# Hand-over of the shared weight buffers from the attention projections to W1 in the last batch on the Pool queue

A Trainium2 kernel in raw Bass, reviewed for correctness before it was run.

## The reference

~~~python
import numpy as np
import jax
import jax.numpy as jnp
def _softmax(x, axis=-1):
    return jax.nn.softmax(x, axis=axis)
def _gelu(x):
    return jax.nn.gelu(x, approximate=True)
def _silu(x):
    return jax.nn.silu(x)
def _sigmoid(x):
    return jax.nn.sigmoid(x)
def _layernorm(x, axis=-1, eps=1e-05):
    m = jnp.mean(x, axis=axis, keepdims=True)
    v = jnp.var(x, axis=axis, keepdims=True)
    return (x - m) / jnp.sqrt(v + eps)
def _scatter_add(tgt, idx, src, axis=0):
    return tgt.at[idx].add(src)
def _segment_sum(src, seg, n):
    return jax.ops.segment_sum(src, seg, n)
kernel_name = 'mk_adj_resnorm_d1_adj_r2_423bc6'
def setup_inputs(seed: int=0):
    np.random.seed(seed)
    _w = jnp.asarray
    def _rec_inputs():
        import jax
        import jax.numpy as jnp
        _gk = jax.random.key(seed)
        x = -0.0001538 + 1 * jax.random.normal(jax.random.fold_in(_gk, 1), (16, 512, 384), jnp.float32)
        _a = jax.random.bernoulli(jax.random.fold_in(_gk, 2), 0.0078125, (16, 512, 512))
        _a = jnp.logical_or(_a, jnp.swapaxes(_a, -1, -2))
        _a = jnp.logical_or(_a, jnp.eye(512, dtype=bool))
        _af = _a.astype(jnp.float32)
        _af = _af * jax.random.uniform(jax.random.fold_in(_gk, 3), (16, 512, 512), jnp.float32, 0.05, 5.06092)
        adj = _af
        return (x, adj)
    x, adj = _rec_inputs()
    def _L0_gnn_setup():
        import jax, jax.numpy as jnp
        import numpy as np
        D_MODEL = 384
        NHEADS = 8
        D_FF = 1536
        B, N = (8, 512)
        EPS = 1e-06
        def _rmsnorm(x, alpha, gamma):
            x = x * jax.lax.rsqrt(jnp.mean(x * x, axis=-1, keepdims=True) + EPS)
            return alpha * x + gamma
        key = jax.random.key(seed)
        ks = jax.random.split(key, 10)
        d, f = (D_MODEL, D_FF)
        s = 1.0 / np.sqrt(d)
        inp = {'x': jax.random.normal(ks[0], (B, N, d), dtype=jnp.float32), 'attn_bias': jax.random.normal(ks[1], (B, N, N), dtype=jnp.float32), 'wq': jax.random.normal(ks[2], (d, d), dtype=jnp.float32) * s, 'bq': jnp.zeros((d,), jnp.float32), 'wk': jax.random.normal(ks[3], (d, d), dtype=jnp.float32) * s, 'bk': jnp.zeros((d,), jnp.float32), 'wv': jax.random.normal(ks[4], (d, d), dtype=jnp.float32) * s, 'bv': jnp.zeros((d,), jnp.float32), 'wo': jax.random.normal(ks[5], (d, d), dtype=jnp.float32) * s, 'bo': jnp.zeros((d,), jnp.float32), 'w1': jax.random.normal(ks[6], (d, f), dtype=jnp.float32) * s, 'b1': jnp.zeros((f,), jnp.float32), 'w2': jax.random.normal(ks[7], (f, d), dtype=jnp.float32) * (1.0 / np.sqrt(f)), 'b2': jnp.zeros((d,), jnp.float32), 'alpha1': jnp.ones((d,), jnp.float32), 'gamma1': jnp.ones((d,), jnp.float32), 'alpha2': jnp.ones((d,), jnp.float32), 'gamma2': jnp.ones((d,), jnp.float32)}
        return inp
    _L0_gnn_all = _L0_gnn_setup()
    _L0_gnn_in = {k: v for k, v in _L0_gnn_all.items() if k in ('wq', 'bq', 'wk', 'bk', 'wv', 'bv', 'wo', 'bo', 'w1', 'b1', 'w2', 'b2', 'alpha1', 'gamma1', 'alpha2', 'gamma2')}
    del _L0_gnn_all
    return {'x': x, 'adj': adj, 'L0_gnn_wq': _L0_gnn_in['wq'], 'L0_gnn_bq': _L0_gnn_in['bq'], 'L0_gnn_wk': _L0_gnn_in['wk'], 'L0_gnn_bk': _L0_gnn_in['bk'], 'L0_gnn_wv': _L0_gnn_in['wv'], 'L0_gnn_bv': _L0_gnn_in['bv'], 'L0_gnn_wo': _L0_gnn_in['wo'], 'L0_gnn_bo': _L0_gnn_in['bo'], 'L0_gnn_w1': _L0_gnn_in['w1'], 'L0_gnn_b1': _L0_gnn_in['b1'], 'L0_gnn_w2': _L0_gnn_in['w2'], 'L0_gnn_b2': _L0_gnn_in['b2'], 'L0_gnn_alpha1': _L0_gnn_in['alpha1'], 'L0_gnn_gamma1': _L0_gnn_in['gamma1'], 'L0_gnn_alpha2': _L0_gnn_in['alpha2'], 'L0_gnn_gamma2': _L0_gnn_in['gamma2']}
def reference(x, adj, L0_gnn_wq, L0_gnn_bq, L0_gnn_wk, L0_gnn_bk, L0_gnn_wv, L0_gnn_bv, L0_gnn_wo, L0_gnn_bo, L0_gnn_w1, L0_gnn_b1, L0_gnn_w2, L0_gnn_b2, L0_gnn_alpha1, L0_gnn_gamma1, L0_gnn_alpha2, L0_gnn_gamma2):
    import jax
    import jax.numpy as jnp
    def _L0_gnn_ref(x, attn_bias, wq, bq, wk, bk, wv, bv, wo, bo, w1, b1, w2, b2, alpha1, gamma1, alpha2, gamma2):
        import jax, jax.numpy as jnp
        import numpy as np
        D_MODEL = 384
        NHEADS = 8
        D_FF = 1536
        B, N = (8, 512)
        EPS = 1e-06
        def _rmsnorm(x, alpha, gamma):
            x = x * jax.lax.rsqrt(jnp.mean(x * x, axis=-1, keepdims=True) + EPS)
            return alpha * x + gamma
        b, n, d = x.shape
        h = NHEADS
        dh = d // h
        scaling = dh ** (-0.5)
        def split_heads(t):
            return t.reshape(b, n, h, dh).transpose(0, 2, 1, 3)
        q = split_heads(x @ wq + bq)
        k = split_heads(x @ wk + bk)
        v = split_heads(x @ wv + bv)
        scores = jnp.einsum('bhqd,bhkd->bhqk', q, k) * scaling
        scores = scores + attn_bias[:, None, :, :]
        attn = jax.nn.softmax(scores, axis=-1)
        ctx = jnp.einsum('bhij,bhjd->bhid', attn, v)
        ctx = ctx.transpose(0, 2, 1, 3).reshape(b, n, d)
        attn_out = ctx @ wo + bo
        x = _rmsnorm(x + attn_out, alpha1, gamma1)
        ff = jax.nn.silu(x @ w1 + b1) @ w2 + b2
        x = _rmsnorm(x + ff, alpha2, gamma2)
        return x
    x = _layernorm(x + _L0_gnn_ref(x, adj, L0_gnn_wq, L0_gnn_bq, L0_gnn_wk, L0_gnn_bk, L0_gnn_wv, L0_gnn_bv, L0_gnn_wo, L0_gnn_bo, L0_gnn_w1, L0_gnn_b1, L0_gnn_w2, L0_gnn_b2, L0_gnn_alpha1, L0_gnn_gamma1, L0_gnn_alpha2, L0_gnn_gamma2), axis=-1)
    return x
_drawn_inputs = setup_inputs
def setup_inputs(seed=0):
    import zlib
    import numpy as np
    out = dict(_drawn_inputs(seed))
    spreads = {'L0_gnn_bq': (0.0, 0.8),
     'L0_gnn_bk': (0.0, 0.8),
     'L0_gnn_bv': (0.0, 0.1),
     'L0_gnn_bo': (0.0, 0.1),
     'L0_gnn_b1': (0.0, 0.34),
     'L0_gnn_b2': (0.0, 0.1),
     'L0_gnn_alpha1': (1.0, 0.2),
     'L0_gnn_gamma1': (1.0, 0.2),
     'L0_gnn_alpha2': (1.0, 0.2),
     'L0_gnn_gamma2': (1.0, 0.2)}
    factors = {}
    for name, (base, spread) in spreads.items():
        noise = np.random.default_rng([zlib.crc32(name.encode()), seed]).standard_normal(out[name].shape)
        drawn = base * np.exp(spread * noise) if base else spread * noise
        out[name] = jnp.asarray(drawn.astype(out[name].dtype))
    for name, factor in factors.items():
        out[name] = (out[name] * factor).astype(out[name].dtype)
    return out
~~~

## The kernel before

This version failed with a data race:

~~~text
RaceCondition: Single-core race (core 0)
WRITE(weights_hi) without proper synchronization with prior op READ(weights_hi) which is PE instruction #5212, but this WRITE is only synchronized with PE instructions through #5210.
Prior Instruction I-4860 :  PE Matmult out=[dt.float32@ps_g1_set:[[512, 128], [1, 512]]] in=[dt.float32r@in_lo_set:[[1536, 128], [1, 512]], dt.float32r@weights_hi_set+256:[[4608, 128], [1, 128]]] start_tensor_calc=False stop_tensor_calc=False tile_size=(128, 128) tile_position=(0, 0) 
Current Instruction I-1562 :  PL TensorCopy wait:S[w1_loaded0]>=16 out=[dt.float32r@weights_hi_set:[[4608, 128], [1, 768]]] in=[dt.float32@adj_first_set:[[2048, 128], [1, 768]]]  update:S[w1_hi_done]++1
~~~

Parts that the change does not touch are left out, as marked.

~~~python
from contextlib import ExitStack
import concourse.bass as bass
from concourse import mybir
FP32 = mybir.dt.float32
FP32R = mybir.dt.float32r
ALU = mybir.AluOpType
ACT = mybir.ActivationFunctionType
P = 128
B, N, D = 16, 512, 384
H = 8
DH = D // H
F = 1536
TT = N // P
KT = D // P
JT = F // P
LAST = B - 1
EPS_RMS = 1e-6
EPS_LN = 1e-5
BIG = 3.0e38
DMA = 16
def pieces_of_head(h, first=0, past=DH):
    out, f, end = [], h * DH + first, h * DH + past
# ... lines 23 to 30 left out
WIDE = 2 * DH + 32
TAIL = 32
TAIL_ROWS = DH - TAIL
GROUP = 32
OWN = 1
COPIED = (0, 2, 3)
COPIES = 2 * len(COPIED) + 1
HIGH, LOW = 0, 1
STACKS = {"q": [(HIGH, 0, 0, DH), (HIGH, DH, 0, DH), (LOW, 2 * DH, 0, TAIL), (LOW, None, TAIL, DH)],
# ... lines 40 to 51 left out
LO = 64
V_COLS = LO + DH
ROWS = 16
assert H * ROWS == P and DH == KT * ROWS and LO == DH + ROWS
CTX_PARTS = V_COLS // ROWS
CTX_LOADS = 4
def is_rest(t, h):
    return int(h != heads_of_tile(t)[0])
STACK_DMAS = {kind: [[sum(is_rest(t, s[0]) == rest for s in stacks_of(kind, t)) for rest in (0, 1)]
                     for t in range(KT)] for kind in "qk"}
PROLOGUE_USES = ["q0", "k0", "q1", "k1", "q2"]
VALUES = ["v0", "v1", "v2", "v3"]
WO_STEPS = ["q0", "k0", "q1", "k1"]
# ... lines 65 to 68 left out
PROJECTIONS = [f"{kind}{t}" for t in range(KT) for kind in "qk"]
SHARED_USES = ["pv7", "v0", "v1", "v2", "v3", "pv0", "k2", "pv1", "pv2", "q0", "k0", "pv3", "q1", "pv4", "k1", "pv5",
# ... lines 71 to 104 left out
class Shared:
    def __init__(self, nc, stack):
        def sb(name, shape, dt=FP32):
            return stack.enter_context(nc.sbuf_tensor(name, shape, dt))
        def sem(name):
            return stack.enter_context(nc.semaphore(name))
# ... lines 111 to 245 left out
def attention_phase(nc, shared, x, xT, adj, wq, bqT, wk, bkT, wv, bvT, wo, bo, w1, b1T, alpha1, gamma1,
                    ctx_dram):
    ctx = ExitStack()
    with ctx:
        def sb(name, shape, dt=FP32):
            return ctx.enter_context(nc.sbuf_tensor(name, shape, dt))
        def pb(name, shape):
            return ctx.enter_context(nc.psum_tensor(name, shape, FP32))
        def sem(name):
            return ctx.enter_context(nc.semaphore(name))
# ... lines 256 to 288 left out
        xT_split = sem("xT_split")
        proj_ready = sem("proj_ready")
        proj_hi = sem("proj_hi")
        proj_lo = sem("proj_lo")
# ... lines 293 to 327 left out
            return 2 * KT * b + proj_at(kind, t) + 1
        def tails_no(b, h):
            return COPIES * (H * b + h + 1)
        def tail(tile, g):
            return tile[g * GROUP:g * GROUP + TAIL_ROWS]
        def wait_stacked(eng, kind, t, rest, b, passed=None):
            n = DMA * STACK_DMAS[kind][t][rest] * (b + 1)
            if passed is None:
                wait_past(eng, stacked[kind][t][rest], n)
            else:
                wait_apart(eng, stacked[kind][t][rest], n, passed)
        block = ctx.enter_context(nc.Block())
        @block.sync
        def _(sp):
            def load_xT(b):
                sp.dma_start(xT_raw[:, :, :], xT[b].rearrange("(k p) n -> p k n", p=P)).then_inc(xT_loaded, DMA)
            def load_adj(tile, b, pair, loaded):
                rows = adj[b, 2 * pair * P:2 * (pair + 1) * P, :]
                sp.dma_start(tile, rows.rearrange("(t p) k -> p t k", p=P)).then_inc(loaded, DMA)
            def load_adj_first(b):
                for pair in range(2):
                    load_adj(adj_first[:, 2 * pair:2 * pair + 2, :], b, pair, adj_first_loaded[pair])
            def load_adj_pair(b, pair):
                wait_apart(sp, logits_ready, score_no(b - 1, H - 1, 2 * pair + 1), consts_loaded)
                load_adj(adj_s[:, 2 * pair:2 * pair + 2, :], b, pair, adj_loaded[pair])
            def stack_projection(b, kind, t, earlier, parts=(0, 1)):
                if not isinstance(earlier, int) or earlier >= 0:
                    wait_apart(sp, scores_ready, score_no(earlier, heads_of_tile(t)[-1], TT - 1), consts_loaded)
                wait_apart(sp, proj_lo, proj_no(b, kind, t), consts_loaded)
                sp.wait_ge(proj_hi, proj_no(b, kind, t))
                for h, part, row, src, n in stacks_of(kind, t):
                    if is_rest(t, h) not in parts:
                        continue
                    to = tail(tails, OWN)[:, h, :] if row is None else wide_of[kind][row:row + n, h, :]
                    sp.dma_start(to.bitcast(FP32), stage[kind][src:src + n, part, :].bitcast(FP32))\
                        .then_inc(stacked[kind][t][is_rest(t, h)], DMA)
            def load_w1(i):
                raw, src, _, _ = w1_part(i)
                sp.dma_start(raw, src).then_inc(w1_loaded[i], DMA)
            def load_ahead():
                for tile, vector in ((shared.bv_c, bvT), (shared.b1_c, b1T), (shared.bo_b, bo.partition_broadcast(P)),
                                     (shared.alpha1_b, alpha1.partition_broadcast(P)),
                                     (shared.gamma1_b, gamma1.partition_broadcast(P))):
                    sp.dma_start(tile[:, :], vector).then_inc(shared.consts_loaded, DMA)
            def load_first_context(i):
                parts = slice(2 * i, min(2 * i + 2, CTX_PARTS))
                sp.dma_start(shared.ctx_raw[:, parts, :], ctx_dram[0, :, parts, :]).then_inc(shared.ctx_loaded, DMA)
            def seam(h):
                if h == 0:
                    sp.wait_ge(logits_ready, score_no(LAST, 0, TT - 1))
                    for i in W1_ORDER[0:2]:
                        load_w1(i)
                if h in W1_AT:
                    sp.wait_ge(w1_lo_done, W1_AT[h] - 1)
                    load_w1(W1_ORDER[W1_AT[h]])
                if h == 6:
                    for par in range(2):
                        sp.wait_ge(ctx_stored[par], DMA * H)
                    sp.wait_ge(shared.ctx_split, KT)
                    shared.load_context(sp, ctx_dram, 1)
            def batch(b, first=False, last=False):
                last_but_one = isinstance(b, int) and b == LAST - 1
                last_but_two = isinstance(b, int) and b == LAST - 2
                def stack_next(kind, t):
                    if not last:
                        stack_projection(b + 1, kind, t, b)
                if last:
                    seam(0)
                stack_projection(b, "q", 2, b - 1)
                if not first and not last:
                    sp.wait_ge(xT_split, KT * (b + 1))
                    load_xT(b + 1)
                if not last:
                    wait_apart(sp, logits_ready, score_no(b, 0, TT - 1), consts_loaded)
                    load_adj_first(b + 1)
                stack_projection(b, "k", 2, b - 1)
                if first:
                    load_ahead()
                if last_but_two:
                    for par in range(2):
                        sp.wait_ge(ctx_stored[par], DMA * H // 2)
                    sp.wait_ge(wo_split, 1)
                    load_first_context(0)
                if last:
                    seam(2)
                if last:
                    seam(3)
                if last_but_two:
                    load_first_context(1)
                if last:
                    seam(4)
                stack_next("q", 0)
                if last_but_two:
                    load_first_context(2)
                stack_next("k", 0)
                if last_but_one:
                    sp.wait_ge(xT_split, KT * B)
                    shared.load_x1_rows(sp, x, 0)
                if last_but_two:
                    load_first_context(3)
                if last:
                    seam(5)
                stack_next("q", 1)
                if not last:
                    load_adj_pair(b + 1, 0)
                    load_adj_pair(b + 1, 1)
                else:
                    seam(6)
                stack_next("k", 1)
            wide = probs[:, :, :].rearrange("p a n -> p (a n)")
            for i, (n, w) in enumerate((("q", wq), ("k", wk), ("v", wv))):
                sp.dma_start(wide[:, i * KT * D:(i + 1) * KT * D].rearrange("p (k n) -> p k n", k=KT),
                             w.rearrange("(k p) n -> p k n", p=P)).then_inc(w_loaded[n], DMA)
                if n == "q":
                    load_xT(0)
                    sp.dma_start(bq_c[:, :], bqT).then_inc(consts_loaded, DMA)
                    sp.dma_start(bk_c[:, :], bkT).then_inc(consts_loaded, DMA)
            load_adj_first(0)
            def stack_pair(t):
                for parts in ((0,), (1,)):
                    for kind in "qk":
                        stack_projection(0, kind, t, -1, parts)
            stack_pair(0)
            for pair in range(2):
                load_adj(adj_s[:, 2 * pair:2 * pair + 2, :], 0, pair, adj_loaded[pair])
            stack_pair(1)
            sp.wait_ge(xT_split, KT)
            load_xT(1)
            sp.dma_start(wo_raw, wo.rearrange("(k p) d -> p k d", p=P)).then_inc(wo_loaded, DMA)
            batch(0, first=True)
            with sp.Fori(1, LAST - 2) as b:
                batch(b)
            batch(LAST - 2)
            batch(LAST - 1)
            batch(LAST, last=True)
        @block.gpsimd
        def _(pool):
            def xT_low(b, k):
                wait_apart(pool, xT_hi_done, KT * b + k + 1, consts_ready)
                pool.tensor_tensor(xT_lo[:, k, :], xT_raw[:, k, :], xT_hi[:, k, :].bitcast(FP32),
                                   ALU.subtract).then_inc(xT_split, 1)
            def xT_split_both(b, k):
                wait_apart(pool, xT_loaded, DMA * (b + 1), consts_ready)
                wait_past(pool, proj_ready, 2 * KT * b)
                pool.nop(nofuse=True)
                pool.tensor_copy(xT_hi[:, k, :], xT_raw[:, k, :]).then_inc(xT_hi_done, 1)
                xT_low(b, k)
            def copy_tails(b, h):
                t = pieces_of_head(h, TAIL, DH)[0][0]
                for kind in "qk":
                    wait_stacked(pool, kind, t, is_rest(t, h), b, consts_ready)
                n = tails_no(b, h) - COPIES + 1
                wait_past(pool, tails_copied, n - 1)
                pool.nop(nofuse=True)
                pool.tensor_copy(wide_of["k"][2 * DH:WIDE, h, :], wide_of["k"][0:TAIL, h, :]).then_inc(tails_copied, 1)
                for g in COPIED:
                    pool.wait_ge(tails_copied, n)
                    pool.nop(nofuse=True)
                    pool.tensor_copy(tail(tails, g)[:, h, :], wide_of["k"][TAIL:DH, h, :]).then_inc(tails_copied, 1)
                    pool.wait_ge(tails_copied, n + 1)
                    pool.nop(nofuse=True)
                    pool.tensor_copy(tail(q_tails, g)[:, h, :], tail(tails, OWN)[:, h, g * P:(g + 1) * P])\
                        .then_inc(tails_copied, 1)
                    n += 2
            def behind_tails(b, h):
                pool.wait_ge(tails_copied, tails_no(b, h))
            def split_w1(i):
                raw, _, hi, lo = w1_part(i)
                pool.wait_ge(w1_loaded[i], DMA)
                pool.tensor_copy(hi, raw).then_inc(w1_hi_done, 1)
                pool.wait_ge(w1_hi_done, W1_ORDER.index(i) + 1)
                pool.tensor_tensor(lo, raw, hi.bitcast(FP32), ALU.subtract).then_inc(w1_lo_done, 1)
            def split_wo():
                behind_tails(0, H - 1)
                pool.wait_ge(wo_loaded, DMA)
                pool.tensor_copy(shared.wo_hi[:, :, :], wo_raw).then_inc(wo_hi_done, 1)
                pool.wait_ge(wo_hi_done, 1)
                pool.tensor_tensor(shared.wo_lo[:, :, :], wo_raw, shared.wo_hi[:, :, :].bitcast(FP32), ALU.subtract)\
                    .then_inc(wo_split, 1)
                pool.wait_ge(wo_split, 1)
            def batch(b, first=False):
                behind_tails(b, H - 1 - len(tail_heads(KT - 1)))
                for k in range(KT):
                    xT_split_both(b + 1, k)
                pool.wait_ge(xT_split, KT * (b + 2))
                for h in tail_heads(KT - 1):
                    copy_tails(b, h)
                if first:
                    split_wo()
                for h in tail_heads(0):
                    copy_tails(b + 1, h)
                if isinstance(b, int) and b == LAST - 1:
                    behind_tails(LAST, tail_heads(0)[-1])
                    shared.divide_context(pool, 0)
                    pool.wait_ge(shared.consts_loaded, 5 * DMA)
                    shared.add_bo(pool, 0)
                    pool.wait_ge(shared.xbo_ready, TT)
                for h in tail_heads(1):
                    copy_tails(b + 1, h)
            def last_batch():
                split_w1(0)
                pool.wait_ge(w1_lo_done, 1)
                copy_tails(LAST, H - 3)
                behind_tails(LAST, H - 3)
                split_w1(3)
                pool.wait_ge(w1_lo_done, 2)
                copy_tails(LAST, H - 2)
                behind_tails(LAST, H - 2)
                split_w1(1)
                pool.wait_ge(w1_lo_done, 3)
                copy_tails(LAST, H - 1)
                behind_tails(LAST, H - 1)
                split_w1(2)
                shared.first_power(pool, 0, 0)
                split_w1(4)
                for t in range(1, TT):
                    shared.first_power(pool, 0, t)
                    shared.add_gamma(pool, 0, t - 1)
                shared.add_gamma(pool, 0, TT - 1)
                split_w1(5)
            pool.memset(v_s[:, :, :, DH:LO].bitcast(FP32), 1.0).then_inc(consts_ready, 1)
            pool.memset(shared.minus_half[:, :], -0.5).then_inc(consts_ready, 1)
            pool.memset(ident[:, :], 0.0).then_inc(consts_ready, 1)
            pool.wait_ge(consts_ready, 3)
            pool.affine_select(out=ident[:, :], in_=ident[:, :], compare_op=ALU.not_equal, fill=1.0,
                               base=0, pattern=[[-1, P]], channel_multiplier=1).then_inc(consts_ready, 1)
            for k in range(KT):
                xT_low(0, k)
            for t in range(KT - 1):
                for h in tail_heads(t):
                    copy_tails(0, h)
            batch(0, first=True)
            with pool.Fori(1, LAST - 1) as b:
                batch(b)
            batch(LAST - 1)
            behind_tails(LAST, H - 1 - len(tail_heads(KT - 1)))
            last_batch()
        @block.scalar
        def _(act):
            def project_hi(b, kind, t, bank):
                act.wait_ge(proj_ready, proj_no(b, kind, t))
                for rest in (0, 1):
                    if t > 0:
                        wait_stacked(act, kind, t - 1, rest, b)
                    else:
                        wait_stacked(act, kind, KT - 1, rest, b - 1)
                bias = bq_c if kind == "q" else bk_c
                nc.scalar.activation(stage[kind][:, 0, :], ps_g[bank][:, :], ACT.Identity,
                                     bias=bias[:, t:t + 1]).then_inc(proj_hi, 1)
            def xT_high(b, k):
                act.wait_ge(xT_loaded, DMA * (b + 1))
                wait_past(act, proj_ready, 2 * KT * b)
                nc.scalar.activation(xT_hi[:, k, :], xT_raw[:, k, :], ACT.Copy).then_inc(xT_hi_done, 1)
            def v_hi(b, kt):
                act.wait_ge(v_ready, TT * b + kt + 1)
                wait_past(act, pv_ready, H * b)
                nc.scalar.activation(v_s[:, kt, :, 0:DH],
                                     ps_g[shared_bank(f"v{kt}")][:, 0:D].rearrange("p (h d) -> p h d", h=H),
                                     ACT.Copy)\
                  .then_inc(v_hi_done, 1)
            def exponent(b, h, qt):
                at = ring(h, qt)
                wait_apart(act, logits_ready, score_no(b, h, qt), consts_ready)
                nc.scalar.activation(probs[:, at, :], probs[:, at, :], ACT.Exp, scale=-1.0,
                                     bias=neg_max[:, at:at + 1]).then_inc(exp_done, 1)
            def pT_high(b, h, qt):
                act.wait_ge(transposed, score_no(b, h, qt))
                wait_past(act, pv_ready, H * b + h - 1)
                nc.scalar.activation(pT_hi[:, h % 2, qt, :, :],
                                     ps_t[qt % 2][:, :].rearrange("p (k i) -> p k i", k=TT), ACT.Copy)\
                  .then_inc(pT_hi_done, 1)
            def stage_context(b, h):
                act.wait_ge(pv_ready, H * b + h + 1)
                wait_past(act, ctx_stored[h % 2], DMA * (H // 2 * b + h // 2))
                bank = shared_bank(f"pv{h}")
                nc.scalar.activation(ctx_stage[0:V_COLS, h % 2, :], ps_g[bank][0:V_COLS, :], ACT.Copy)\
                  .then_inc(ctx_staged, 1)
                shared.store_context(act, ctx_dram, b, h)
            def context(k):
                if k == 0:
                    act.wait_ge(shared.consts_loaded, 5 * DMA)
                    act.wait_ge(proj_ready, 2 * KT * B)
                shared.context_high(act, xT_hi, 0, k)
            def batch(b, first=False, last=False):
                def high(step):
                    if not left_out(step, b):
                        project_hi(batch_of(step, b), step[0], int(step[1]), shared_bank(step))
                def square(t):
                    if last:
                        shared.first_square(act, 0, t)
                pT_high(b, 0, 0)
                if not first:
                    stage_context(b - 1, 6)
                exponent(b, 1, 0)
                pT_high(b, 0, 1)
                if not first:
                    stage_context(b - 1, 7)
                pT_high(b, 0, 2)
                if not first:
                    v_hi(b, 0)
                pT_high(b, 0, 3)
                if not first:
                    v_hi(b, 1)
                exponent(b, 1, 1)
                pT_high(b, 1, 0)
                exponent(b, 1, 2)
                pT_high(b, 1, 1)
                if not first:
                    v_hi(b, 2)
                exponent(b, 1, 3)
                if not first:
                    v_hi(b, 3)
                else:
                    project_hi(0, "q", 2, shared_bank("q2", prologue=True))
                pT_high(b, 1, 2)
                pT_high(b, 1, 3)
                exponent(b, 2, 0)
                exponent(b, 2, 1)
                pT_high(b, 2, 0)
                exponent(b, 2, 2)
                exponent(b, 2, 3)
                high("k2")
                pT_high(b, 2, 1)
                stage_context(b, 0)
                pT_high(b, 2, 2)
                exponent(b, 3, 0)
                pT_high(b, 2, 3)
                exponent(b, 3, 1)
                exponent(b, 3, 2)
                exponent(b, 3, 3)
                if last:
                    context(0)
                    context(1)
                pT_high(b, 3, 0)
                pT_high(b, 3, 1)
                exponent(b, 4, 0)
                stage_context(b, 1)
                if last:
                    context(2)
                pT_high(b, 3, 2)
                exponent(b, 4, 1)
                pT_high(b, 3, 3)
                exponent(b, 4, 2)
                exponent(b, 4, 3)
                pT_high(b, 4, 0)
                stage_context(b, 2)
                high("q0")
                pT_high(b, 4, 1)
                pT_high(b, 4, 2)
                exponent(b, 5, 0)
                high("k0")
                pT_high(b, 4, 3)
                square(0)
                exponent(b, 5, 1)
                stage_context(b, 3)
                pT_high(b, 5, 0)
                exponent(b, 5, 2)
                pT_high(b, 5, 1)
                exponent(b, 5, 3)
                exponent(b, 6, 0)
                square(1)
                high("q1")
                pT_high(b, 5, 2)
                exponent(b, 6, 1)
                pT_high(b, 5, 3)
                exponent(b, 6, 2)
                stage_context(b, 4)
                exponent(b, 6, 3)
                pT_high(b, 6, 0)
                pT_high(b, 6, 1)
                square(2)
                exponent(b, 7, 0)
                pT_high(b, 6, 2)
                pT_high(b, 6, 3)
                exponent(b, 7, 1)
                high("k1")
                exponent(b, 7, 2)
                exponent(b, 7, 3)
                pT_high(b, 7, 0)
                pT_high(b, 7, 1)
                stage_context(b, 5)
                square(3)
                if not last:
                    exponent(b + 1, 0, 0)
                    exponent(b + 1, 0, 1)
                pT_high(b, 7, 2)
                if not last:
                    exponent(b + 1, 0, 2)
                pT_high(b, 7, 3)
                high("q2")
                if not last:
                    exponent(b + 1, 0, 3)
            for k in range(KT):
                xT_high(0, k)
            act.wait_ge(consts_loaded, 2 * DMA)
            act.wait_ge(consts_ready, 4)
            act.wait_ge(bq_scaled, 1)
            def prologue_hi(step):
                project_hi(0, step[0], int(step[1]), shared_bank(step, prologue=True))
            for step in PROLOGUE_USES[:2]:
                prologue_hi(step)
# ... lines 729 to 929 left out
        def _(pe):
# ... lines 931 to 951 left out
            def project(kind, t, bank, first=False):
                cols = slice(t * P, (t + 1) * P)
                three_passes(ps_g[bank][:, :],
                             [((w_hi[kind][:, k, cols], w_lo[kind][:, k, cols]),
                               (xT_hi[:, k, :], xT_lo[:, k, :])) for k in range(KT)], proj_ready,
                             split=xT_split if first else None)
            def project_v(kt):
# ... lines 959 to 1129 left out
def feed_forward_phase(nc, shared, x, ctx_dram, w2, b2, alpha2, gamma2, out):
    ctx = ExitStack()
    with ctx:
        def sb(name, shape, dt=FP32):
            return ctx.enter_context(nc.sbuf_tensor(name, shape, dt))
        def pb(name, shape):
            return ctx.enter_context(nc.psum_tensor(name, shape, FP32))
        def sem(name):
            return ctx.enter_context(nc.semaphore(name))
        BUFS = 3
# ... lines 1140 to 1195 left out
        JC = JT // 3
        CHUNKS = []
# ... lines 1198 to 1200 left out
        CHUNK_AT = {2: 0, 7: 1, 10: 2}
        CTX_AT = {4: 0, 5: 1, 6: 2}
        WO_AT = {8: 0, 9: 1, 10: 2, 11: 3}
# ... lines 1204 to 1501 left out
def transformer_layer(nc, x, xT, adj, wq, bqT, wk, bkT, wv, bvT, wo, bo, w1, b1T, w2, b2,
                      alpha1, gamma1, alpha2, gamma2, out):
    ctx_dram = nc.dram_tensor("ctx_dram", (B, P, CTX_PARTS, N), FP32, kind="Internal").ap()
# ... lines 1505 to 1508 left out
def kernel(x, adj, **layer):
# ... lines 1510 to 1528 left out
    for name, a in ins:
        arrays[f"in_{name}"] = _np.ascontiguousarray(a)
        args.append(nc.dram_tensor(f"in_{name}", a.shape, mybir.dt.from_np(a.dtype), kind="ExternalInput").ap())
    args.append(nc.dram_tensor("out_0", (B, N, D), FP32, kind="ExternalOutput").ap())
# ... lines 1533 to 1536 left out
~~~

## The change

In the last batch the Pool engine splits W1 into high and low float32r parts and stores them in the buffers that held the q, k and v projection weights, so the feed-forward phase finds W1 ready. The change makes the Pool queue wait, before the first W1 split, until all `2 * KT * B` q and k projections have completed on the tensor engine. No projection still reads the old weights when the new ones land. The reported read, a q projection of tile 2, comes under that count.

~~~diff
--- before.py
+++ after.py
@@ -524,8 +524,9 @@
                     pool.wait_ge(shared.xbo_ready, TT)
                 for h in tail_heads(1):
                     copy_tails(b + 1, h)
             def last_batch():
+                pool.wait_ge(proj_ready, 2 * KT * B)
                 split_w1(0)
                 pool.wait_ge(w1_lo_done, 1)
                 copy_tails(LAST, H - 3)
                 behind_tails(LAST, H - 3)
~~~

## The check

The check is the build for the chip, then a run in the instruction-level simulator with its race detector on. The run must end, and the outputs must be finite and agree with the reference within bounds. The ways it can end:

A. it passes
B. a data race: two accesses to the same memory (SBUF, PSUM or DRAM) that nothing orders, a PSUM bank conflict among them
C. a semaphore race: a wait that different increments can meet, or an increment or clear that is not ordered with a wait and can change what the wait sees
D. deadlock or hang: instructions wait on each other for ever, whether the build finds the cycle, the simulator stops, or the run times out
E. NaN or inf turns up in an output or on the way
F. wrong values: finite, but they differ from the reference by more than the check allows
G. a read of memory that was never written or still holds another tile's data, or an access out of bounds
H. the build refuses the kernel: no space, an operand or instruction that the hardware rules do not allow, or a check of the builder such as low-precision accumulation
I. the chip stops the program with an error

## The review, before the run

**Reported race.** The reader is a matmul on `weights_hi_set+256` with 128 stationary columns and `in_lo` moving. That is k=0, columns 256 to 383, so the q projection of tile 2. The writer is the first `split_w1(0)`, into columns 0 to 767.

Before the change, Pool knew about PE through earlier tails, `w1_loaded[0]` and the `proj_ready` wait in `xT_split_both`, which in `batch(LAST - 1)` asks only for `2 * KT * LAST`, the projections of the batches before the last. SP issues that load in `seam(0)` after `sp.wait_ge(logits_ready, score_no(LAST, 0, TT - 1))`. The scalar order puts `high("q2")` just before `exponent(b + 1, 0, 3)`, so q2 of the last batch sits beside the head-0 scores. Logits being ready therefore does not cover q2.

**Does the new wait cover every reader?** `proj_no` returns `2 * KT * b + proj_at(kind, t) + 1`. PROJECTIONS runs q0, k0, q1, k1, q2, k2, so k2 is sixth of each batch. With KT=3 and B=16, the wait for 96 is met by k2 of batch 15, the last q or k projection.

The v projections also read these buffers (parts 3 and 4 fall on v columns) and do not count in `proj_ready`. SHARED_USES lists `v0..v3`, `pv0`, then `k2`. On ACT, `v_hi(b, 3)` precedes `high("k2")`, and pv0 consumes v. PE matmuls complete in program order, as the Trainium skill's TensorE page states, so k2 stands for the v reads too. The unseen PE body must keep that order. `context(k)` already relies on the same count before overwriting `xT_hi`.

The low half is written by the `tensor_tensor` after `w1_hi_done`, so it is behind the same wait. Parts 3, 1, 2, 4 and 5 follow on the same queue.

**Can 96 be reached while Pool stands there?**
- k2 of the last batch needs xT split for batch 15. Pool's `batch(LAST - 1)` has done that before `last_batch`.
- Tails end in tile 0 for heads 0 and 1, tile 1 for heads 2 to 4, and tile 2 for heads 5 to 7. Pool has copied heads 0 to 4 of the last batch, so the scores ahead of k2 can run.
- `copy_tails(LAST, H - 3)` already waits for stacked q2 and k2, which require k2 projected. The new wait adds no dependence that the queue did not meet one step later.
- SP runs `stack_projection(b, "k", 2, b - 1)` before `seam(2)`, the first place that can wait for `w1_lo_done`. SP does not need the W1 split to deliver k2.
- ACT's `project_hi` for k2 waits on the stacked DMAs of tile 1, with no Pool W1 work among them.

No cycle is found.

**W1 raw staging.** `seam(0)` loads two parts after the head-0 logits have left `adj_first`. Each later part waits for `w1_lo_done >= W1_AT[h] - 1`; with two staging places, the third needs one split finished. The later split only delays SP. The `w1_part` and `W1_AT` lines are not shown.

**Semaphores.** The visible code increments `proj_ready` only through the PE projections, and Pool and ACT already wait on it. 96 is a constant, so there is no loop-register trouble. W1 loads have one semaphore per part. The standalone wait before the fused `w1_loaded0` wait follows the pattern in `split_wo`.

**Shapes and numerics.** No operand, tile or arithmetic changes. A source order that previously allowed overwritten weights is now ordered, so values should only improve.

**Least trusted place.** Everything after the former stop is unproved by the earlier run: the remaining W1 parts, `first_power` and `add_gamma`, and the feed-forward phase. The second weak point is the PE order of the v projections against k2, which is inferred from SHARED_USES and ACT. An ordering gap there would show as another data race.

Chances: A 80%, B 11%, C 2%, D 3%, E 0.5%, F 2%, G 0.5%, H 0.7%, I 0.3%.

Forecast: A.

## The result

The version passed the check. It also gave the right result on a Trainium2 chip.

## Why

**What decides it.** The two versions differ in one line, `pool.wait_ge(proj_ready, 2 * KT * B)`. Without it the run stopped on Pool's write of `weights_hi`, ordered only through PE instruction #5210, although #5212 reads the old contents. With it the run passed with the detector on, and the chip gave the right result.

**Why the old order fell short.** The racing copy waited on `w1_loaded0`. SP issues that load in `seam(0)`, after `sp.wait_ge(logits_ready, score_no(LAST, 0, TT - 1))`. That says head 0 has its logits.

In SP's last batch `seam(0)` stands before `stack_projection(b, "q", 2, b - 1)`, so SP had not yet waited for q2. Pool's own `behind_tails(LAST, H - 1 - len(tail_heads(KT - 1)))` reaches head 4, whose tail columns 224 to 239 lie in tile 1. Neither path mentions tile 2 of the last batch. The reported read, 128 columns from +256, fits the tile-2 slice of the q weights.

**Why 96 is the right count.** `proj_no` gives `2 * KT * b + proj_at(kind, t) + 1`. With B = 16 and KT = 3, six projections a batch make 96 in all. If `proj_at` follows PROJECTIONS, q2 of the last batch is 95 and k2 is 96. The wait stands before the first overwrite on Pool's queue, so every part of W1 is behind it. The low half comes later still, after `pool.wait_ge(w1_hi_done, W1_ORDER.index(i) + 1)`.

ACT already used this count for the same kind of hand-over: `act.wait_ge(proj_ready, 2 * KT * B)` in `context` stands before `xT_hi` is handed to `shared.context_high`, which seems to write it again; its body is not printed.

**Why only the first split was exposed to the q and k reads.** After part 0, Pool runs `copy_tails(LAST, H - 3)`. The tail of head 5 begins at column 272, in tile 2, so this waits for the stacked q2 and k2. SP issues those DMAs only after `proj_hi` and `proj_lo` report them. Parts 3, 1, 2, 4 and 5 were therefore behind all q and k projections even before the change.

**Why it does not hang.** Pool already needed k2 one step later, for that same head 5. The new wait moves that need forward past part 0 alone. On SP, the k2 stack stands before `seam(2)`, so SP's later waits for `w1_lo_done` come after it has stacked k2.

**Slips that could have broken it (not run).**
- A count of 95 covers the reported read but leaves k2 free to race with part 0, if part 0's columns hold k weights.
- A count of `2 * KT * (B + 1)`, or 102, is never reached and Pool hangs.
- The same wait after `split_w1(0)` leaves the reported race in place.
- The same wait before the tile-1 tails of the last batch could close a cycle, if PE issues scores that need those tails before k2.

**What the evidence does not settle.** The v projections read the same buffers and do not appear in the q and k count. They are safe if PE issues them before k2, as SHARED_USES suggests. The PE order itself is not in the printed code. The clean run agrees with it but does not show which line gives it. Nor does the run show whether a smaller count would have passed.

## On a chip

A simulator pass leaves open the real timing of the engines; here a chip run also came out right, though one right result could not by itself prove the ordering. The order should hold on silicon because the Trainium skill's PSUM page says an increment attached to an engine instruction fires on its completion; that `proj_ready` is attached to the matmul is inferred from its being passed to `three_passes`, whose body is not printed.

## The review in hindsight

The forecast was right. The deciding step was "Does the new wait cover every reader?": it counted 96 to k2 of the last batch rather than stopping at q2, the reader the detector had named. The deadlock check was also sound, because it found that "`copy_tails(LAST, H - 3)` already waits for stacked q2 and k2".

That sentence held one more conclusion that was not drawn. If Pool meets k2 one step later anyway, then only `split_w1(0)` was exposed to the q and k reads, and all later parts were already safe against them.

At least two statements were given as fact without a line to support them: "parts 3 and 4 fall on v columns" depends on the layout of `weights_hi` and on `w1_part`, and "two staging places" on the same unseen lines. Neither carried the forecast. The v projections were rightly named as a weak point and left as an inference.

## What to carry to other kernels

When a buffer changes owner, check that the new writer is ordered behind the last reader of the old contents on every engine and under every semaphore, not just behind the reader in the race message; count those readers out from the loop bounds. A wait on the arrival of the new data gives no order against a reader on another engine that the loading queue had not waited for, directly or through other waits, before it issued the load. For a wait moved earlier on a queue, check whether the queue already met the same condition later, and what work in between could be needed to satisfy it.
